# A change to a kernel

A Trainium2 kernel in Tile for eight cores. Each change is traced through the code before it is run; then its result is given, and at the end why.

## The inputs

From the reference program:

~~~python
kernel_name = 'mk_adaln_d1_jaxref_r8_807a4a'
~~~

The reference program's inputs, by name, type and shape, before any split over the cores:

~~~text
L0_attn_x: bfloat16 [16, 256, 128]
L0_attn_W_Q: bfloat16 [128, 128]
L0_attn_W_K: bfloat16 [128, 128]
L0_attn_W_V: bfloat16 [128, 128]
L0_attn_W_O: bfloat16 [128, 128]
L0_ffn_ln_w: bfloat16 [128]
L0_ffn_Wg: bfloat16 [128, 8]
L0_ffn_bg: bfloat16 [8]
L0_ffn_W1a: bfloat16 [8, 128, 512]
L0_ffn_b1a: bfloat16 [8, 512]
L0_ffn_W1b: bfloat16 [8, 128, 512]
L0_ffn_b1b: bfloat16 [8, 512]
L0_ffn_W2: bfloat16 [8, 512, 128]
L0_ffn_b2: bfloat16 [8, 128]
L0_c: bfloat16 [16, 128]
L0_wmod: bfloat16 [128, 768]
~~~

## The kernel

This version passes the check below.

~~~python
from contextlib import ExitStack
import numpy as np
import ml_dtypes
import concourse.bass as bass
import concourse.tile as tile
from concourse import mybir
F32, BF, F16 = mybir.dt.float32, mybir.dt.bfloat16, mybir.dt.float16
A = mybir.AluOpType
AX = mybir.AxisListType
AF = mybir.ActivationFunctionType
def input_shard_spec():
    eight = ("core_a", "core_b", "hbm")
    return {"L0_attn_x": (eight, None, None), "L0_c": (eight, None)}
def _tables():
    theta = 1.0 / 10000.0 ** (np.arange(0, 8, 2, dtype=np.float32) / 8)
    ang = np.outer(np.arange(256, dtype=np.float32), theta)
    ang = np.concatenate([ang, ang], -1)
    cos, sin = np.cos(ang).T, np.sin(ang).T
    tq = np.concatenate([cos, sin, cos, sin], 0)
    tk = np.concatenate([cos, cos, sin, sin], 0)
    return np.stack([np.tile(tq, (4, 1)), np.tile(tk, (4, 1))], 1).astype(np.float16)
def _selections():
    ident = np.eye(128, dtype=np.float32)
    flip = np.zeros((8, 8), np.float32)
    for i in range(4):
        flip[i + 4, i] = -1.0
        flip[i, i + 4] = 1.0
    plain = np.eye(8, dtype=np.float32)
    sel = np.zeros((2, 128, 512), np.float32)
    for h in range(16):
        g, j = divmod(h, 4)
        c0 = g * 128 + j * 32
        for side, parts in enumerate(((plain, flip, plain, flip), (plain, plain, flip, flip))):
            for k, part in enumerate(parts):
                sel[side, 8 * h : 8 * h + 8, c0 + 8 * k : c0 + 8 * k + 8] = part
    return np.concatenate([ident, sel[0], sel[1]], 1).astype(ml_dtypes.bfloat16)
def _masks():
    big = -1e30
    k = np.arange(32)[:, None, None]
    j = np.arange(4)[None, :, None]
    n = np.arange(128)[None, None, :]
    a1 = np.where(32 * j + k > n, big, 0.0)
    rep = np.tile(np.eye(32)[:, None, :], (1, 4, 1))
    oh = np.zeros((32, 4, 128))
    for g in range(4):
        oh[g, g, :] = -1.0
    one = np.concatenate([m.reshape(32, -1) for m in (a1[:, 0:1], rep, oh, a1[:, 1:])], 1)
    a2 = np.where(n > 32 * j + k, big, 0.0).reshape(32, -1)
    tiled = np.tile(one, (4, 1))
    return np.concatenate([tiled[:, 0:768], np.tile(a2, (4, 1)), tiled[:, 768:]], 1).astype(ml_dtypes.bfloat16)
def kernel(tc: tile.TileContext, ins: dict, outs: list) -> None:
    nc = tc.nc
    x_in, out = ins["L0_attn_x"], outs[0]
    V, S, G, T = nc.vector, nc.scalar, nc.gpsimd, nc.tensor
    SCALE = float(1.0 / np.sqrt(8.0))
    SPLIT = 4
    tab_d = nc.inline_tensor(_tables(), name="rope_tables")
    sel_d = nc.inline_tensor(_selections(), name="selections")
    msk_d = nc.inline_tensor(_masks(), name="masks")
    with tc.sbuf_pool(name="const", bufs=1) as C, tc.sbuf_pool(name="work", bufs=2) as W, tc.psum_pool(
        name="ps", bufs=2
    ) as PS, ExitStack() as order:
        EN = mybir.EngineType
        order.enter_context(tc.manual_schedule(engines={EN.PE}))
        def ring(name="r"):
            return PS.tile([128, 2, 512], F32, tag="r", bufs=3, name=name)
        def small(dt=F32, name="m"):
            return PS.tile([128, 512 if dt == F32 else 1024], dt, tag="m", bufs=2, name=name)
        x = C.tile([128, 2, 2, 128], BF, name="x")
        nc.sync.dma_start(out=x[:], in_=x_in.rearrange("b (p i) d -> p b i d", i=2))
        cT = C.tile([128, 2], BF, name="cT")
        S.dma_start(out=cT[:], in_=ins["L0_c"].rearrange("b d -> d b"))
        sel = C.tile([128, 1152], BF, name="sel")
        wqkvo = C.tile([128, 4, 128], BF, name="wqkvo")
        wmod = C.tile([128, 768], BF, name="wmod")
        S.dma_start(out=wqkvo[:, 0, :], in_=ins["L0_attn_W_Q"][:, :])
        nc.sync.dma_start(out=sel[:], in_=sel_d[:, :])
        S.dma_start(out=wmod[:, 0:256], in_=ins["L0_wmod"][:, 0:256])
        S.dma_start(out=wqkvo[:, 1, :], in_=ins["L0_attn_W_K"][:, :])
        tab = C.tile([128, 2, 256], F16, name="tab")
        nc.sync.dma_start(out=tab[:], in_=tab_d[:, :, :])
        msk = C.tile([128, 1664], BF, name="msk")
        nc.sync.dma_start(out=msk[:, 0:1408], in_=msk_d[:, 0:1408])
        nc.sync.dma_start(out=wmod[:, 256:768], in_=ins["L0_wmod"][:, 256:768])
        nc.sync.dma_start(out=wqkvo[:, 2, :], in_=ins["L0_attn_W_V"][:, :])
        nc.sync.dma_start(out=wqkvo[:, 3, :], in_=ins["L0_attn_W_O"][:, :])
        rep = msk[:, 128:256].rearrange("p (g n) -> p g n", g=4)
        oh = msk[:, 256:768].rearrange("p (g n) -> p g n", g=4)
        a2 = msk[:, 768:1280].rearrange("p (j n) -> p j n", j=4)
        a1 = [msk[:, 0:128]] + [msk[:, 1280 + 128 * k : 1408 + 128 * k] for k in range(3)]
        lnw = C.tile([128, 1], BF, name="lnw")
        nc.sync.dma_start(out=lnw[:], in_=ins["L0_ffn_ln_w"].rearrange("(d one) -> d one", one=1))
        wg = C.tile([128, 8], BF, name="wg")
        nc.sync.dma_start(out=wg[:], in_=ins["L0_ffn_Wg"][:, :])
        bg = C.tile([128, 8], BF, name="bg")
        nc.sync.dma_start(out=bg[:], in_=ins["L0_ffn_bg"][:].partition_broadcast(128))
        w1a = [C.tile([128, 512], BF, name=f"w1a{e}") for e in range(8)]
        w1b = [C.tile([128, 512], BF, name=f"w1b{e}") for e in range(8)]
        w2 = [C.tile([128, 4, 128], BF, name=f"w2{e}") for e in range(8)]
        b1a = C.tile([128, 8, 4], BF, name="b1a")
        b1b = C.tile([128, 8, 4], BF, name="b1b")
        b2 = C.tile([8, 128], BF, name="b2")
        nc.sync.dma_start(out=b1a[:], in_=ins["L0_ffn_b1a"].rearrange("e (p c) -> p e c", c=4))
        nc.sync.dma_start(out=b1b[:], in_=ins["L0_ffn_b1b"].rearrange("e (p c) -> p e c", c=4))
        nc.sync.dma_start(out=b2[:], in_=ins["L0_ffn_b2"][:, :])
        for e in range(8):
            nc.sync.dma_start(out=w1a[e][:], in_=ins["L0_ffn_W1a"][e])
            nc.sync.dma_start(out=w1b[e][:], in_=ins["L0_ffn_W1b"][e])
            nc.sync.dma_start(out=w2[e][:], in_=ins["L0_ffn_W2"][e].rearrange("(p c) d -> p c d", c=4))
        nc.sync.dma_start(out=msk[:, 1408:1664], in_=msk_d[:, 1408:1664])
        S.preload_act_table_set("exp_and_others")
        wz = C.tile([128, 512], BF, name="wz")
        V.memset(wz[:], 0.0)
        pwz = small(name="pwz")
        def warm(p, n):
            for _ in range(n):
                T.matmul(p[:, 0:512], wz[:, 0:128], wz[:], start=True, stop=True, skip_group_check=True)
        warm(pwz, 10)
        ident = sel[:, 0:128]
        id16 = C.tile([128, 128], F16, name="id16")
        zero = C.tile([128, 1], F32, name="zero")
        one16 = C.tile([128, 1], F16, name="one16")
        V.memset(one16[:], 1.0)
        va = [C.tile([128, 2, 16, 9], F16, name=f"va{b}") for b in range(2)]
        mz = [C.tile([128, 256], BF, name=f"mz{b}") for b in range(2)]
        for b in range(2):
            G.memset(mz[b][:], 0.0)
            G.memset(va[b][:], 1.0)
        st = C.tile([128, 2, 2, 6], F32, name="st")
        mv = C.tile([128, 2, 2, 2], F32, name="mv")
        z = [C.tile([128, 2, 128], F16, name=f"z{b}") for b in range(2)]
        mhalf = C.tile([128, 2], F32, name="mhalf")
        V.memset(mhalf[:], -0.5)
        def rsqrt(dst, src, eps):
            V.tensor_scalar_add(dst, src, float(eps))
            G.tensor_tensor(dst, dst, mhalf[:], A.pow)
        def ln1(b):
            rs = W.tile([128, 2], F32, name="rs")
            for i in range(2):
                V.bn_stats(st[:, b, i, :], x[:, b, i, :])
            for i in range(2):
                V.bn_aggr(mv[:, b, i, :], st[:, b, i, :])
            rsqrt(rs[:], mv[:, b, :, 1], 1e-5)
            for i in range(2):
                V.tensor_scalar(z[b][:, i, :], x[:, b, i, :], mv[:, b, i, 0:1], rs[:, i : i + 1], A.subtract, A.mult)
        ln1(0)
        V.tensor_copy(id16[:], ident)
        cs = C.tile([128, 2], F32, name="cs")
        S.activation(cs[:], cT[:], AF.Exp, scale=-1.0)
        V.tensor_scalar_add(cs[:], cs[:], 1.0)
        V.reciprocal(cs[:], cs[:])
        sc = C.tile([128, 2], F16, name="sc")
        V.tensor_mul(sc[:], cs[:], cT[:])
        scb = C.tile([128, 2, 128], F16, name="scb")
        G.tensor_copy(scb[:], sc[:].unsqueeze(2).to_broadcast([128, 2, 128]))
        pm = small(name="pm")
        for k in range(2):
            T.matmul(pm[:, 2 * k : 2 * k + 2], wmod[:, k * 128 : (k + 1) * 128], sc[:], start=k == 0, stop=k == 1, skip_group_check=True)
        mT = C.tile([128, 4], F32, name="modT")
        V.tensor_copy(mT[:, 0:2], pm[:, 0:2])
        V.tensor_scalar_add(mT[:, 2:4], pm[:, 2:4], 1.0)
        ln1(1)
        wqk = C.tile([128, 2, 512], BF, name="wqk")
        p = ring("pw")
        for i in range(2):
            T.matmul(p[:, i, :], wqkvo[:, i, :], sel[:, 128 + 512 * i : 640 + 512 * i], start=True, stop=True)
        for i in range(2):
            S.copy(wqk[:, i, :], p[:, i, :])
        h1 = [C.tile([128, 256], F16, name=f"h1{b}") for b in range(2)]
        qt = [C.tile([128, 4, 256], F16, name=f"qt{b}") for b in range(2)]
        kt = [C.tile([128, 4, 256], F16, name=f"kt{b}") for b in range(2)]
        def h1_of(b):
            pz = small(F16, "pz")
            for i in range(2):
                T.transpose(pz[:, i * 128 : (i + 1) * 128], z[b][:, i, :], id16[:])
            dst = h1[b][:].rearrange("d (p i) -> d i p", i=2)
            src = pz[:, 0:256].rearrange("d (i p) -> d i p", i=2)
            if b == 0:
                V.tensor_scalar(dst, src, mT[:, 2 + b : 3 + b], mT[:, b : b + 1], A.mult, A.add)
            else:
                S.activation(dst, src, AF.Identity, bias=mT[:, b : b + 1], scale=mT[:, 2 + b : 3 + b])
        def proj(b, side):
            p = ring("pqk")
            for g in range(4):
                T.matmul(p[:, g // 2, (g % 2) * 256 : (g % 2) * 256 + 256], wqk[:, side, g * 128 : (g + 1) * 128], h1[b][:], start=g % 2 == 0, stop=g % 2 == 1, skip_group_check=True)
            return p[:].rearrange("p k (g s) -> p (k g) s", g=2)
        def tabb(side, lo, hi):
            return tab[:, side : side + 1, lo:hi].to_broadcast([128, 4, hi - lo])
        def rope(dst, src, side, lo, hi):
            V.tensor_tensor(dst[:, :, lo:hi], src[:, :, lo:hi], tabb(side, lo, hi), A.mult)
        def p1_mm(b, slots, js):
            vs = {j: slots[j // 2 % len(slots)][:].rearrange("p j (g i t) -> p j g i t", g=4, i=2)[:, j % 2] for j in js}
            for g in range(4):
                for i in range(2):
                    for j in js:
                        r = slice(32 * j, 32 * j + 32)
                        T.matmul(vs[j][:, g, i, :], qt[b][r, g, i * 128 : (i + 1) * 128], kt[b][r, g, 0:64], start=g == 0 and i == 0, stop=False, skip_group_check=True)
            for c in range(2):
                for j in js:
                    r = slice(32 * j, 32 * j + 32)
                    T.matmul(vs[j][:, :, 0, 32 * c : 32 * c + 32], a1[c][r, :], rep[r, :, :], start=False, stop=c == 1, skip_group_check=True)
        def p1_max(b, h, slot, i):
            dst = mz[b][:].rearrange("p (j k) -> p j k", j=4)[:, 2 * h : 2 * h + 2, 0:8]
            src = slot[:].rearrange("p j (m t) -> p j m t", t=64)
            if i is not None:
                dst = dst.rearrange("p j (g i) -> p j g i", i=2)[:, :, :, i]
                src = slot[:].rearrange("p j (g i t) -> p j g i t", g=4, i=2)[:, :, :, i, :]
            V.tensor_reduce(dst, src, AX.X, A.max)
        def p1_half(b, h):
            slot = ring("p1")
            p1_mm(b, [slot], (2 * h, 2 * h + 1))
            p1_max(b, h, slot, None)
        mrow = [C.tile([128, 2, 128], BF, name=f"mrow{b}") for b in range(2)]
        def m_rows(b, i, bias):
            pt = small(BF, "pt")
            T.transpose(pt[:, 0:128], mz[b][:].rearrange("p (c i) -> p i c", i=2)[:, i, :], ident)
            V.tensor_scalar_add(mrow[b][:, i, :], pt[:, 0:128], bias)
        def p1_true(b):
            mview = mz[b][:].rearrange("p (j g i) -> p j g i", j=4, i=2)
            for i in range(2):
                for tb in range(i + 1):
                    for h in range(2):
                        p = ring("p1")
                        for g in range(4):
                            for jj in range(2):
                                r = slice(64 * h + 32 * jj, 64 * h + 32 * jj + 32)
                                T.matmul(p[:, jj, g * 128 : (g + 1) * 128], qt[b][r, g, i * 128 : (i + 1) * 128], kt[b][r, g, tb * 128 : (tb + 1) * 128], start=g == 0, stop=g == 3 and tb != i, skip_group_check=True)
                        if tb == i:
                            for jt in range(4):
                                for jj in range(2):
                                    r = slice(64 * h + 32 * jj, 64 * h + 32 * jj + 32)
                                    T.matmul(p[:, jj, :].rearrange("p (g n) -> p g n", g=4)[:, :, 32 * jt : 32 * jt + 32], a1[jt][r, :], rep[r, :, :], start=False, stop=jt == 3, skip_group_check=True)
                        dst = mview[:, 2 * h : 2 * h + 2, 0:4, i]
                        ms = W.tile([128, 2, 4], F32, name="ms")
                        V.tensor_reduce(ms[:], p[:].rearrange("p j (g t) -> p j g t", g=4), AX.X, A.max)
                        if tb == 0:
                            V.tensor_copy(dst, ms[:])
                        else:
                            V.tensor_tensor(dst, dst, ms[:], A.max)
        avs, o16 = {}, {}
        den = C.tile([128, 2, 2], F32, name="den")
        def fill(b, i, tb):
            slots = [ring("p2"), ring("p2")]
            for g in range(4):
                for j in range(4):
                    r = slice(32 * j, 32 * j + 32)
                    T.matmul(slots[j // 2][:, j % 2, g * 128 : (g + 1) * 128], kt[b][r, g, tb * 128 : (tb + 1) * 128], qt[b][r, g, i * 128 : (i + 1) * 128], start=g == 0, stop=False, skip_group_check=True)
            for g in range(4):
                for j in range(4):
                    r = slice(32 * j, 32 * j + 32)
                    T.matmul(slots[j // 2][:, j % 2, g * 128 : (g + 1) * 128], oh[r, g, :], mrow[b][r, i, :], start=False, stop=g == 3 and i != tb, skip_group_check=True)
            if i == tb:
                for c in range(4):
                    for j in range(4):
                        r = slice(32 * j, 32 * j + 32)
                        T.matmul(slots[j // 2][:, j % 2, :].rearrange("p (g n) -> p g n", g=4)[:, :, 32 * c : 32 * c + 32], a2[r, c, :], rep[r, :, :], start=False, stop=c == 3, skip_group_check=True)
            ps = []
            for h in range(2):
                pe = W.tile([128, 8, 128], BF, name="pe", bufs=6)
                S.activation(pe[:], slots[h][:].rearrange("p j (g s) -> p (j g) s", g=4), AF.Exp, scale=SCALE)
                ps.append(pe)
            return ps
        def values(b, i, tb, ps):
            if tb == 0:
                avs[i] = small(name="av")
            av = avs[i]
            T.matmul(av[:, 144:512], wz[:, 0:128], wz[:, 0:368], start=tb == 0, stop=False, skip_group_check=True)
            for h in range(2):
                for jj in range(2):
                    for g in range(4):
                        hd = 4 * g + 2 * h + jj
                        T.matmul(av[:, 9 * hd : 9 * hd + 9], ps[h][:, 4 * jj + g, :], va[b][:, tb, hd, :], start=False, stop=tb == i and h + jj + g == 5, skip_group_check=True)
            if tb == i:
                avv = av[:, 0:144].rearrange("p (h k) -> p h k", k=9)
                rd = W.tile([128, 16], F32, name="rd")
                V.reciprocal(rd[:], avv[:, :, 8])
                o = W.tile([128, 16, 8], F16, name="o")
                V.tensor_tensor(o[:], avv[:, :, 0:8], rd[:].unsqueeze(2).to_broadcast([128, 16, 8]), A.mult)
                V.tensor_reduce(den[:, b, i : i + 1], avv[:, :, 8], AX.X, A.max)
                o16[i] = o
        x1 = [C.tile([128, 2, 128], F32, name=f"x1{b}") for b in range(2)]
        xnT = C.tile([128, 2, 256], F16, name="xnT")
        wgt = [C.tile([128, 2, 8], F32, name=f"wgt{b}") for b in range(2)]
        w16 = [C.tile([128, 2, 8], F16, name=f"w16{b}") for b in range(2)]
        acc = [C.tile([128, 2, 128], F32, name=f"acc{b}") for b in range(2)]
        def out_t(b):
            po = small(F16, "po")
            for i in range(2):
                T.transpose(po[:, i * 128 : (i + 1) * 128], o16[i][:].rearrange("p h k -> p (h k)"), id16[:])
            oT = W.tile([128, 256], F16, name="oT")
            (S.copy if b else V.tensor_copy)(oT[:], po[:, 0:256])
            return oT
        def out_proj(b, oT):
            ov_ = oT[:].rearrange("d (p i) -> d i p", i=2)
            px = small(name="px")
            for i in range(2):
                T.matmul(px[:, i * 128 : (i + 1) * 128], ov_[:, i, :], wo[:, b, :], start=i == 0, stop=False, skip_group_check=True)
                T.matmul(px[:, i * 128 : (i + 1) * 128], ident, x[:, b, i, :], start=False, stop=i == 1, skip_group_check=True)
            return px
        def ln2(b, px):
            pv = px[:, 0:256].rearrange("p (i d) -> p i d", i=2)
            st2 = W.tile([128, 2, 6], F32, name="st2")
            mv2 = W.tile([128, 2, 2], F32, name="mv2")
            r2 = W.tile([128, 2], F32, name="r2")
            y = W.tile([128, 2, 128], F32, name="y")
            h = W.tile([128, 2, 128], F16, name="h")
            ss = W.tile([128, 2], F32, name="ss")
            xn = W.tile([128, 2, 128], F16, name="xn")
            for i in range(2):
                V.bn_stats(st2[:, i, :], pv[:, i, :])
            for i in range(2):
                V.bn_aggr(mv2[:, i, :], st2[:, i, :])
            rsqrt(r2[:], mv2[:, :, 1], 1e-5)
            for i in range(2):
                V.scalar_tensor_tensor(y[:, i, :], pv[:, i, :], mv2[:, i, 0:1], cb1[:, b, :], A.subtract, A.mult)
            S.copy(x1[b][:], pv)
            yield
            for i in range(2):
                V.scalar_tensor_tensor(h[:, i, :], y[:, i, :], r2[:, i : i + 1], sb[:, b, :], A.mult, A.add)
            for i in range(2):
                sq = W.tile([128, 128], F16, name="sq")
                V.scalar_tensor_tensor(sq[:], h[:, i, :], 1.0, h[:, i, :], A.mult, A.mult, accum_out=ss[:, i : i + 1])
            rsqrt(ss[:], ss[:], 128.0 * float(np.finfo(np.float32).eps))
            yield
            for i in range(2):
                V.tensor_scalar(xn[:, i, :], h[:, i, :], ss[:, i : i + 1], None, A.mult)
            yield
            pt = small(F16, "pxn")
            for i in range(2):
                T.transpose(pt[:, i * 128 : (i + 1) * 128], xn[:, i, :], id16[:])
            V.tensor_scalar(xnT[:, b, :], pt[:, 0:256], lnw2[:], None, A.mult)
            yield
        wT = [C.tile([8, 256], F16, name=f"wT{b}") for b in range(2)]
        def router(b):
            pl = small(name="pl")
            for i in range(2):
                T.matmul(pl[:, 8 * i : 8 * i + 8], xnT[:, b, i * 128 : (i + 1) * 128], wg[:], start=i == 0, stop=i == 1, skip_group_check=True)
            lg = W.tile([128, 2, 8], F32, name="lg")
            top = W.tile([128, 2, 8], F32, name="top")
            nv = W.tile([128, 2], F32, name="nv")
            ex = W.tile([128, 2, 8], F32, name="ex")
            V.tensor_tensor(lg[:], pl[:, 0:16].rearrange("p (i e) -> p i e", i=2), bg[:].unsqueeze(1).to_broadcast([128, 2, 8]), A.add)
            for i in range(2):
                V.max(top[:, i, :], lg[:, i, :])
            V.tensor_tensor(nv[:], top[:, :, 0], top[:, :, 1], A.add)
            V.scalar_tensor_tensor(ex[:], nv[:].unsqueeze(2).to_broadcast([128, 2, 8]), -0.5, lg[:], A.mult, A.add)
            S.activation(ex[:], ex[:], AF.Tanh, bias=zero[:])
            yield
            V.tensor_scalar(ex[:], ex[:], 0.5, 0.5, A.mult, A.add)
            for i in range(2):
                V.scalar_tensor_tensor(wgt[b][:, i, :], lg[:, i, :], top[:, i, 1:2], ex[:, i, :], A.is_ge, A.mult)
            V.tensor_copy(w16[b][:], wgt[b][:])
            yield
        def gates_t(b):
            pw = small(F16, "pw")
            for i in range(2):
                T.transpose(pw[0:8, i * 128 : (i + 1) * 128], w16[b][:, i, :], id16[:])
            S.copy(wT[b][:], pw[0:8, 0:256])
        def add_bias(b):
            pb = small(name="pb")
            for i in range(2):
                T.matmul(pb[:, i * 128 : (i + 1) * 128], wT[b][:, i * 128 : (i + 1) * 128], b2[:], start=i == 0, stop=i == 1, skip_group_check=True)
            bt = W.tile([128, 2, 128], F32, name="bt")
            S.copy(bt[:], pb[:, 0:256].rearrange("p (i d) -> p i d", i=2))
            G.tensor_tensor(acc[b][:], acc[b][:], bt[:], A.add)
        h1_of(0)
        pq = proj(0, 0)
        rope(qt[0], pq, 0, 0, 256)
        pk = proj(0, 1)
        rope(kt[0], pk, 1, 0, 64)
        h1_of(1)
        s0 = [ring("p1"), ring("p1")]
        p1_mm(0, s0, (0, 1, 2, 3))
        rope(kt[0], pk, 1, 64, 256)
        p1_max(0, 0, s0[0], 0)
        p1_max(0, 1, s0[1], 0)
        p1_max(0, 0, s0[0], 1)
        modb = C.tile([128, 2, 4, 128], F32, name="modb")
        def modulation(b):
            pmb = small(name="pmb")
            warm(pmb, 1)
            T.matmul(pmb[:], scb[:, b, :], wmod[:, 256:768], start=True, stop=True)
            S.copy(modb[:, b, :, :], pmb[:].rearrange("p (k d) -> p k d", k=4))
        qk1 = [C.tile([128, 4, 256], F16, name=f"qk1{k}") for k in range(2)]
        pq1 = proj(1, 0)
        S.copy(qk1[0][:], pq1)
        pvo = small(name="pvo")
        warm(pvo, 2)
        T.matmul(pvo[:, 0:128], wqkvo[:, 2, :], ident, start=True, stop=False, skip_group_check=True)
        T.matmul(pvo[:, 128:256], wqkvo[:, 3, :], ident, start=False, stop=True, skip_group_check=True)
        wv = C.tile([128, 128], BF, name="wv")
        S.copy(wv[:], pvo[:, 0:128])
        woT = C.tile([128, 128], F32, name="woT")
        S.copy(woT[:], pvo[:, 128:256])
        def vals(b):
            pv = small(name="pv")
            warm(pv, 1)
            for i in range(2):
                T.matmul(pv[:, i * 128 : (i + 1) * 128], h1[b][:, i * 128 : (i + 1) * 128], wv[:], start=i == 0, stop=i == 1, skip_group_check=True)
            S.copy(va[b][:, :, :, 0:8], pv[:, 0:256].rearrange("p (q h i) -> p q h i", q=2, h=16))
        BIAS = float(72.0 / SCALE)
        m_rows(0, 0, BIAS)
        p1_max(0, 1, s0[1], 1)
        modulation(0)
        pk1 = proj(1, 1)
        S.copy(qk1[1][:], pk1)
        P = {(0, 0): fill(0, 0, 0)}
        m_rows(0, 1, BIAS)
        V.tensor_tensor(qt[1][:], qk1[0][:], tabb(0, 0, 256), A.mult)
        V.tensor_tensor(kt[1][:], qk1[1][:], tabb(1, 0, 256), A.mult)
        vals(0)
        ga = C.tile([128, 2, 128], F32, name="ga")
        gb = C.tile([128, 2, 128], F32, name="gb")
        wo = C.tile([128, 2, 128], F16, name="wo")
        def clamp(E, dst, raw, nm):
            pos = C.tile([128, 2, 128], F32, name=nm + "pos")
            hi = C.tile([128, 2, 128], F32, name=nm + "hi")
            lo = C.tile([128, 2, 128], F32, name=nm + "lo")
            E.tensor_scalar(pos[:], raw, 0.0, 0.5, A.is_ge, A.mult)
            E.tensor_scalar(hi[:], raw, 0.25, -0.25, A.max, A.add)
            E.tensor_scalar(lo[:], raw, -0.25, 0.25, A.min, A.add)
            E.tensor_scalar(pos[:], pos[:], 1.0, -0.25, A.mult, A.add)
            E.tensor_tensor(hi[:], hi[:], lo[:], A.add)
            E.tensor_tensor(dst[:], hi[:], pos[:], A.add)
        order.enter_context(tc.manual_schedule(engines={EN.DVE, EN.Activation}))
        p1_half(1, 0)
        vals(1)
        modulation(1)
        p1_half(1, 1)
        P[0, 1] = fill(0, 1, 0)
        values(0, 0, 0, P[0, 0])
        for i in range(2):
            m_rows(1, i, BIAS)
        P[0, 2] = fill(0, 1, 1)
        values(0, 1, 0, P[0, 1])
        clamp(V, ga, modb[:, :, 0, :], "ga")
        for b in range(2):
            G.tensor_tensor(wo[:, b, :], woT[:], ga[:, b, :], A.mult)
        cb1 = C.tile([128, 2, 128], F16, name="cb1")
        sb = C.tile([128, 2, 128], F16, name="sb")
        G.tensor_scalar(cb1[:], modb[:, :, 2, :], 1.0, None, A.add)
        G.tensor_copy(sb[:], modb[:, :, 1, :])
        lnw2 = C.tile([128, 1], F32, name="lnw2")
        G.tensor_scalar(lnw2[:], lnw[:], float(np.sqrt(128.0)), None, A.mult)
        P[1, 0] = fill(1, 0, 0)
        values(0, 1, 1, P[0, 2])
        P[1, 1] = fill(1, 1, 0)
        oT0 = out_t(0)
        values(1, 0, 0, P[1, 0])
        l0 = ln2(0, out_proj(0, oT0))
        next(l0)
        P[1, 2] = fill(1, 1, 1)
        next(l0)
        values(1, 1, 0, P[1, 1])
        next(l0)
        values(1, 1, 1, P[1, 2])
        S.activation(zero[:], wz[:, 0:1], AF.Silu)
        next(l0)
        oT1 = out_t(1)
        clamp(G, gb, modb[:, :, 3, :], "gb")
        wgb = [[C.tile([128, 2, 128], F32, name=f"wgb{b}{k}") for k in range(1 + b)] for b in range(2)]
        t1 = [C.tile([128, 2, 128], F32, name=f"t1{b}") for b in range(2)]
        mine = [C.tile([128, 2, 128], BF, name=f"mine{b}") for b in range(2)]
        def ab_mm(e, c, lo, n):
            p = ring("ab")
            xs = xnT[:].rearrange("p b s -> p (b s)")[:, lo : lo + n]
            T.matmul(p[:, 0, 0:n], w1a[e][:].rearrange("p (f c) -> p c f", c=4)[:, c, :], xs, start=True, stop=True)
            T.matmul(p[:, 1, 0:n], w1b[e][:].rearrange("p (f c) -> p c f", c=4)[:, c, :], xs, start=True, stop=True)
            return p
        def ab_glu(p, e, c, n, keep=None):
            s_ = W.tile([128, 512], F16, name="s_", bufs=3)
            S.activation(s_[:, 0:n], p[:, 0, 0:n], AF.Silu, bias=b1a[:, e, c : c + 1])
            u_ = W.tile([128, 512], F16, name="u_", bufs=8) if keep is None else keep[c]
            V.scalar_tensor_tensor(u_[:, 0:n], p[:, 1, 0:n], b1b[:, e, c : c + 1], s_[:, 0:n], A.add, A.mult)
            return u_
        def gate_rows(b, e, k):
            G.tensor_tensor(wgb[b][k][:], gb[:, b : b + 1, :].to_broadcast([128, 2, 128]), wgt[b][:, :, e : e + 1].to_broadcast([128, 2, 128]), A.mult)
        def residual(b):
            G.tensor_tensor(t1[b][:], acc[b][:], gb[:, b : b + 1, :].to_broadcast([128, 2, 128]), A.mult)
            G.tensor_tensor(t1[b][:], t1[b][:], x1[b][:], A.add)
        def down(py, e, us, bs, cs_):
            nt = 2 * len(bs)
            for q in range(nt):
                for c in cs_:
                    T.matmul(py[:, q * 128 : (q + 1) * 128], us[c][:, q * 128 : (q + 1) * 128], w2[e][:, c, :], start=q + c == 0, stop=q == nt - 1 and c == 3, skip_group_check=True)
        def join(e, py, bs, on_act):
            for k, b in enumerate(bs):
                src = py[:, 256 * k : 256 * k + 256].rearrange("p (i d) -> p i d", i=2)
                first_ = e == 0 and b == 0 or e == SPLIT and b == 1
                yw = acc[b] if first_ else W.tile([128, 2, 128], F32, name="yw", bufs=4)
                kind = ends.get((e, b))
                if kind is not None:
                    V.tensor_tensor(yw[:], src, wgb[b][kind][:], A.mult)
                    if kind == 0:
                        V.tensor_tensor(mine[b][:], yw[:], t1[b][:], A.add)
                    else:
                        G.tensor_tensor(t1[b][:], t1[b][:], yw[:], A.add)
                    continue
                if b in on_act:
                    for i in range(2):
                        S.activation(yw[:, i, :], src[:, i, :], AF.Copy, scale=wgt[b][:, i, e : e + 1])
                else:
                    V.tensor_tensor(yw[:], src, wgt[b][:, :, e : e + 1].to_broadcast([128, 2, 128]), A.mult)
                if not first_:
                    G.tensor_tensor(acc[b][:], acc[b][:], yw[:], A.add)
        carry = [C.tile([128, 256], F16, name=f"carry{c}") for c in range(4)]
        def run(items, hooks={}, todo=None, hold=False, begun=()):
            begun = list(begun)
            def at(item, k):
                for f in hooks.get((item, k), ()):
                    f()
            for item, (e, lo, n, bs, on_act) in enumerate(items):
                us, last = [], item == len(items) - 1
                for c in range(4):
                    p = begun.pop(0) if begun else ab_mm(e, c, lo, n)
                    us.append(ab_glu(p, e, c, n, carry if last and hold else None))
                    at(item, c)
                    if c == 1 and todo:
                        py, rest_, e_, us_, bs_, act_ = todo
                        down(py, e_, us_, bs_, rest_)
                        join(e_, py, bs_, act_)
                        at(item, "join")
                if hold and last:
                    return e, us, bs, on_act
                py = small(name="py")
                down(py, e, us, bs, (0, 1))
                at(item, "down")
                todo = (py, (2, 3), e, us, bs, on_act)
            py, rest_, e_, us_, bs_, act_ = todo
            down(py, e_, us_, bs_, rest_)
            join(e_, py, bs_, act_)
        ends = {(7, 0): 0, (SPLIT - 2, 1): 1, (SPLIT - 1, 1): 0}
        first = [(e, 0, 256, (0,), (0,) if e % 2 else ()) for e in range(SPLIT)]
        both = [(e, 0, 512, (0, 1), (1,)) for e in range(SPLIT, 8)]
        rest = [(e, 256, 256, (1,), (1,)) for e in range(SPLIT)]
        flag = C.tile([1, 1], mybir.dt.int32, name="flag")
        def unsafe():
            bad = C.tile([128, 4], F16, name="bad")
            V.tensor_scalar(bad[:], den[:].rearrange("p b i -> p (b i)"), 1e36, None, A.is_gt)
            pf = small(name="pf")
            T.matmul(pf[0:1, 0:4], one16[:], bad[:], start=True, stop=True)
            V.tensor_reduce(flag[:], pf[0:1, 0:4], AX.X, A.max)
        begun = [ab_mm(*first[0][:1], c, *first[0][1:3]) for c in range(2)]
        l1 = ln2(1, out_proj(1, oT1))
        r0 = router(0)
        step = lambda g: (lambda: next(g))
        next(l1)
        next(r0)
        held = run(
            first,
            {
                (0, 1): [step(l1)],
                (0, 2): [step(r0)],
                (0, 3): [step(l1)],
                (0, "down"): [unsafe],
                (1, 1): [step(l1)],
                (2, 3): [lambda: gates_t(0)],
            },
            hold=True,
            begun=begun,
        )
        every = [C.tile([128, 8, 256], BF, name=f"every{b}") for b in range(2)]
        ov = out.rearrange("(r b) (p i) d -> b p r (i d)", b=2, i=2)
        nb = len(both)
        def finish(cc, held):
            def send(b):
                cc.remote_dma_broadcast_einops(every[b][:], mine[b][:].rearrange("p i d -> p (i d)"), remote_sem=cc.sems[b], repeat="R p f -> S p R f")
            run(
                both + rest,
                {
                    (0, 1): [step(r1)],
                    (0, 3): [step(r1)],
                    (1, 1): [lambda: gates_t(1)],
                    (1, 3): [lambda: add_bias(0)],
                    (2, 1): [lambda: add_bias(1), lambda: gate_rows(0, 7, 0)],
                    (nb - 1, 3): [lambda: residual(0)],
                    (nb, "join"): [lambda: send(0)],
                    (nb + 1, 0): [lambda: gate_rows(1, SPLIT - 1, 0), lambda: gate_rows(1, SPLIT - 2, 1)],
                    (nb + 2, 2): [lambda: residual(1)],
                },
                (small(name="py"), (0, 1, 2, 3), *held),
            )
            send(1)
        with tc.collective(replica_groups=[list(range(8))], shared_outs=[every[0][:], every[1][:]], sems=2) as cc:
            reg = nc.values_load(flag[0:1, 0:1], min_val=0, max_val=512)
            with tc.If(reg == 0, preferred_fallthrough_block=True) as safe:
                r1 = router(1)
                finish(cc, held)
            with safe.Else():
                for b in range(2):
                    p1_true(b)
                    for i in range(2):
                        m_rows(b, i, 0.0)
                    for i in range(2):
                        for tb in range(i + 1):
                            values(b, i, tb, fill(b, i, tb))
                    for _ in ln2(b, out_proj(b, out_t(b))):
                        pass
                for _ in router(0):
                    pass
                gates_t(0)
                r1 = router(1)
                finish(cc, run(first, hold=True))
            for b in range(2):
                cc.wait_inc(cc.sems[b], 16, acquire=[every[b][:]])
        for b in range(2):
            for k in range(2):
                (nc.sync, nc.scalar)[k * b].dma_start(out=ov[b, :, 4 * k : 4 * k + 4], in_=every[b][:, 4 * k : 4 * k + 4, :])
~~~

## The check

Each version is built for the chip and then run in the instruction-level simulator with its race detector on. The run must end, and the outputs must be finite and agree with the reference within bounds. A version can fail by a data race, a semaphore race, a deadlock, NaN or inf, wrong values, a read of memory that it has not written, or a refusal by the build. The simulator fills memory that was never written with NaN and refuses most reads of bytes that still belong to an earlier tile. Tile gives a tile its slot at its first write; tiles of one tag take their slots in the order in which the code first writes them, while other ready work may be reordered; a deadlock over slots is found when the kernel is built. The race detector takes semaphore waits and drains, with what follows from them, as order. Queue order serves between TensorE's matmuls and transposes, except in the row-tile case below; on another engine it does not order a compute instruction's write after an earlier compute instruction's read, whatever the distance. It also counts as data races, when nothing orders them, two engines on one PSUM bank and 32-partition quadrant, reads included; two matmuls from different row tiles of one tiling mode into one bank and quadrant; and two Pool instructions in which different Q7 cores both read or both write the same 16 partitions, the cores being counted from each operand's start partition. A wait on an engine's compute instruction covers its earlier compute instructions. Most reads of SBUF or PSUM bytes last written under another tensor's name are refused, padding included.

## Change 1, to the kernel above

~~~diff
--- before.py
+++ after.py
@@ -313,7 +313,6 @@
             rsqrt(r2[:], mv2[:, :, 1], 1e-5)
             for i in range(2):
                 V.scalar_tensor_tensor(y[:, i, :], pv[:, i, :], mv2[:, i, 0:1], cb1[:, b, :], A.subtract, A.mult)
-            S.copy(x1[b][:], pv)
             yield
             for i in range(2):
                 V.scalar_tensor_tensor(h[:, i, :], y[:, i, :], r2[:, i : i + 1], sb[:, b, :], A.mult, A.add)
@@ -321,6 +320,7 @@
                 sq = W.tile([128, 128], F16, name="sq")
                 V.scalar_tensor_tensor(sq[:], h[:, i, :], 1.0, h[:, i, :], A.mult, A.mult, accum_out=ss[:, i : i + 1])
             rsqrt(ss[:], ss[:], 128.0 * float(np.finfo(np.float32).eps))
+            S.copy(x1[b][:], pv)
             yield
             for i in range(2):
                 V.tensor_scalar(xn[:, i, :], h[:, i, :], ss[:, i : i + 1], None, A.mult)
@@ -328,6 +328,7 @@
             pt = small(F16, "pxn")
             for i in range(2):
                 T.transpose(pt[:, i * 128 : (i + 1) * 128], xn[:, i, :], id16[:])
+            yield
             V.tensor_scalar(xnT[:, b, :], pt[:, 0:256], lnw2[:], None, A.mult)
             yield
         wT = [C.tile([8, 256], F16, name=f"wT{b}") for b in range(2)]
@@ -335,6 +336,7 @@
             pl = small(name="pl")
             for i in range(2):
                 T.matmul(pl[:, 8 * i : 8 * i + 8], xnT[:, b, i * 128 : (i + 1) * 128], wg[:], start=i == 0, stop=i == 1, skip_group_check=True)
+            yield
             lg = W.tile([128, 2, 8], F32, name="lg")
             top = W.tile([128, 2, 8], F32, name="top")
             nv = W.tile([128, 2], F32, name="nv")
@@ -344,6 +346,7 @@
                 V.max(top[:, i, :], lg[:, i, :])
             V.tensor_tensor(nv[:], top[:, :, 0], top[:, :, 1], A.add)
             V.scalar_tensor_tensor(ex[:], nv[:].unsqueeze(2).to_broadcast([128, 2, 8]), -0.5, lg[:], A.mult, A.add)
+            yield
             S.activation(ex[:], ex[:], AF.Tanh, bias=zero[:])
             yield
             V.tensor_scalar(ex[:], ex[:], 0.5, 0.5, A.mult, A.add)
@@ -355,14 +358,18 @@
             pw = small(F16, "pw")
             for i in range(2):
                 T.transpose(pw[0:8, i * 128 : (i + 1) * 128], w16[b][:, i, :], id16[:])
+            yield
             S.copy(wT[b][:], pw[0:8, 0:256])
+            yield
         def add_bias(b):
             pb = small(name="pb")
             for i in range(2):
                 T.matmul(pb[:, i * 128 : (i + 1) * 128], wT[b][:, i * 128 : (i + 1) * 128], b2[:], start=i == 0, stop=i == 1, skip_group_check=True)
+            yield
             bt = W.tile([128, 2, 128], F32, name="bt")
             S.copy(bt[:], pb[:, 0:256].rearrange("p (i d) -> p i d", i=2))
             G.tensor_tensor(acc[b][:], acc[b][:], bt[:], A.add)
+            yield
         h1_of(0)
         pq = proj(0, 0)
         rope(qt[0], pq, 0, 0, 256)
@@ -483,109 +490,119 @@
             for q in range(nt):
                 for c in cs_:
                     T.matmul(py[:, q * 128 : (q + 1) * 128], us[c][:, q * 128 : (q + 1) * 128], w2[e][:, c, :], start=q + c == 0, stop=q == nt - 1 and c == 3, skip_group_check=True)
-        def join(e, py, bs, on_act):
-            for k, b in enumerate(bs):
-                src = py[:, 256 * k : 256 * k + 256].rearrange("p (i d) -> p i d", i=2)
-                first_ = e == 0 and b == 0 or e == SPLIT and b == 1
-                yw = acc[b] if first_ else W.tile([128, 2, 128], F32, name="yw", bufs=4)
-                kind = ends.get((e, b))
-                if kind is not None:
-                    V.tensor_tensor(yw[:], src, wgb[b][kind][:], A.mult)
-                    if kind == 0:
-                        V.tensor_tensor(mine[b][:], yw[:], t1[b][:], A.add)
-                    else:
-                        G.tensor_tensor(t1[b][:], t1[b][:], yw[:], A.add)
-                    continue
-                if b in on_act:
-                    for i in range(2):
-                        S.activation(yw[:, i, :], src[:, i, :], AF.Copy, scale=wgt[b][:, i, e : e + 1])
+        def gate(e, py, bs, k, act):
+            b = bs[k]
+            src = py[:, 256 * k : 256 * k + 256].rearrange("p (i d) -> p i d", i=2)
+            first_ = e == 0 and b == 0 or e == SPLIT and b == 1
+            yw = acc[b] if first_ else W.tile([128, 2, 128], F32, name="yw", bufs=4)
+            kind = ends.get((e, b))
+            if kind is not None:
+                V.tensor_tensor(yw[:], src, wgb[b][kind][:], A.mult)
+                if kind == 0:
+                    V.tensor_tensor(mine[b][:], yw[:], t1[b][:], A.add)
                 else:
-                    V.tensor_tensor(yw[:], src, wgt[b][:, :, e : e + 1].to_broadcast([128, 2, 128]), A.mult)
-                if not first_:
-                    G.tensor_tensor(acc[b][:], acc[b][:], yw[:], A.add)
+                    G.tensor_tensor(t1[b][:], t1[b][:], yw[:], A.add)
+                return
+            if act:
+                for i in range(2):
+                    S.activation(yw[:, i, :], src[:, i, :], AF.Copy, scale=wgt[b][:, i, e : e + 1])
+            else:
+                V.tensor_tensor(yw[:], src, wgt[b][:, :, e : e + 1].to_broadcast([128, 2, 128]), A.mult)
+            if not first_:
+                G.tensor_tensor(acc[b][:], acc[b][:], yw[:], A.add)
         carry = [C.tile([128, 256], F16, name=f"carry{c}") for c in range(4)]
-        def run(items, hooks={}, todo=None, hold=False, begun=()):
+        steps = [(e, 0, 256, (0,)) for e in range(SPLIT)] + [(e, 0, 512, (0, 1)) for e in range(SPLIT, 8)] + [(e, 256, 256, (1,)) for e in range(SPLIT)]
+        us = {}
+        def slots(lo, hi, hooks, begun=()):
             begun = list(begun)
-            def at(item, k):
-                for f in hooks.get((item, k), ()):
+            pys = {}
+            for k in range(lo, hi):
+                m, c = divmod(k, 4)
+                e, at, n, bs = steps[m]
+                p = begun.pop(0) if begun else ab_mm(e, c, at, n)
+                us[k] = ab_glu(p, e, c, n, carry if m == SPLIT - 1 else None)
+                for q in (4, 6):
+                    d = k - q
+                    if d >= 0 and d % 4 == 0:
+                        finish_step(d // 4, (q - 4, q - 3), pys)
+                for f in hooks.get(k, ()):
                     f()
-            for item, (e, lo, n, bs, on_act) in enumerate(items):
-                us, last = [], item == len(items) - 1
-                for c in range(4):
-                    p = begun.pop(0) if begun else ab_mm(e, c, lo, n)
-                    us.append(ab_glu(p, e, c, n, carry if last and hold else None))
-                    at(item, c)
-                    if c == 1 and todo:
-                        py, rest_, e_, us_, bs_, act_ = todo
-                        down(py, e_, us_, bs_, rest_)
-                        join(e_, py, bs_, act_)
-                        at(item, "join")
-                if hold and last:
-                    return e, us, bs, on_act
-                py = small(name="py")
-                down(py, e, us, bs, (0, 1))
-                at(item, "down")
-                todo = (py, (2, 3), e, us, bs, on_act)
-            py, rest_, e_, us_, bs_, act_ = todo
-            down(py, e_, us_, bs_, rest_)
-            join(e_, py, bs_, act_)
+                d = k - 7
+                if d >= 0 and d % 4 == 0:
+                    gates_of(d // 4, pys, True)
+            if hi == 4 * len(steps):
+                for q in (0, 2):
+                    finish_step(len(steps) - 1, (q, q + 1), pys)
+                gates_of(len(steps) - 1, pys, True)
+        def finish_step(m, cs_, pys):
+            e, at, n, bs = steps[m]
+            if cs_[0] == 0:
+                pys[m] = small(name="py")
+            down(pys[m], e, [us[4 * m + c] for c in range(4)] if cs_[0] else [us[4 * m + c] for c in range(2)], bs, cs_)
+            if cs_[0]:
+                gates_of(m, pys, False)
+        def on_act(m, k):
+            return len(steps[m][3]) == 2 and k == 1 or len(steps[m][3]) == 1 and m % 2 == 0
+        def gates_of(m, pys, act):
+            e, at, n, bs = steps[m]
+            for k in range(len(bs)):
+                if on_act(m, k) and (e, bs[k]) not in ends:
+                    if act:
+                        gate(e, pys[m], bs, k, True)
+                elif not act:
+                    gate(e, pys[m], bs, k, False)
         ends = {(7, 0): 0, (SPLIT - 2, 1): 1, (SPLIT - 1, 1): 0}
-        first = [(e, 0, 256, (0,), (0,) if e % 2 else ()) for e in range(SPLIT)]
-        both = [(e, 0, 512, (0, 1), (1,)) for e in range(SPLIT, 8)]
-        rest = [(e, 256, 256, (1,), (1,)) for e in range(SPLIT)]
         flag = C.tile([1, 1], mybir.dt.int32, name="flag")
         def unsafe():
             bad = C.tile([128, 4], F16, name="bad")
             V.tensor_scalar(bad[:], den[:].rearrange("p b i -> p (b i)"), 1e36, None, A.is_gt)
+            yield
             pf = small(name="pf")
             T.matmul(pf[0:1, 0:4], one16[:], bad[:], start=True, stop=True)
+            yield
             V.tensor_reduce(flag[:], pf[0:1, 0:4], AX.X, A.max)
-        begun = [ab_mm(*first[0][:1], c, *first[0][1:3]) for c in range(2)]
-        l1 = ln2(1, out_proj(1, oT1))
-        r0 = router(0)
-        step = lambda g: (lambda: next(g))
-        next(l1)
-        next(r0)
-        held = run(
-            first,
-            {
-                (0, 1): [step(l1)],
-                (0, 2): [step(r0)],
-                (0, 3): [step(l1)],
-                (0, "down"): [unsafe],
-                (1, 1): [step(l1)],
-                (2, 3): [lambda: gates_t(0)],
-            },
-            hold=True,
-            begun=begun,
+            yield
+        def ahead(n):
+            return [ab_mm(0, c, 0, 256) for c in range(n)]
+        def step(g):
+            return lambda: next(g)
+        begun = ahead(2)
+        l1, r0, r1, ok, g0 = ln2(1, out_proj(1, oT1)), router(0), router(1), unsafe(), gates_t(0)
+        L, R0, R1, U, G0 = step(l1), step(r0), step(r1), step(ok), step(g0)
+        R0()
+        slots(
+            0,
+            16,
+            {0: [L], 1: [L], 2: [R0], 3: [L, R0], 4: [R0], 5: [U], 6: [L], 7: [L], 8: [U], 9: [U, G0], 10: [G0, R1], 11: [R1], 12: [R1], 14: [R1]},
+            begun,
         )
         every = [C.tile([128, 8, 256], BF, name=f"every{b}") for b in range(2)]
         ov = out.rearrange("(r b) (p i) d -> b p r (i d)", b=2, i=2)
-        nb = len(both)
-        def finish(cc, held):
+        def finish(cc):
             def send(b):
                 cc.remote_dma_broadcast_einops(every[b][:], mine[b][:].rearrange("p i d -> p (i d)"), remote_sem=cc.sems[b], repeat="R p f -> S p R f")
-            run(
-                both + rest,
+            G1, B0, B1 = step(gates_t(1)), step(add_bias(0)), step(add_bias(1))
+            slots(
+                16,
+                48,
                 {
-                    (0, 1): [step(r1)],
-                    (0, 3): [step(r1)],
-                    (1, 1): [lambda: gates_t(1)],
-                    (1, 3): [lambda: add_bias(0)],
-                    (2, 1): [lambda: add_bias(1), lambda: gate_rows(0, 7, 0)],
-                    (nb - 1, 3): [lambda: residual(0)],
-                    (nb, "join"): [lambda: send(0)],
-                    (nb + 1, 0): [lambda: gate_rows(1, SPLIT - 1, 0), lambda: gate_rows(1, SPLIT - 2, 1)],
-                    (nb + 2, 2): [lambda: residual(1)],
+                    17: [G1],
+                    18: [G1],
+                    19: [B0, lambda: gate_rows(0, 7, 0)],
+                    20: [B0],
+                    21: [B1],
+                    22: [B1],
+                    32: [lambda: residual(0)],
+                    35: [lambda: send(0)],
+                    37: [lambda: gate_rows(1, SPLIT - 1, 0), lambda: gate_rows(1, SPLIT - 2, 1)],
+                    43: [lambda: residual(1)],
                 },
-                (small(name="py"), (0, 1, 2, 3), *held),
             )
             send(1)
         with tc.collective(replica_groups=[list(range(8))], shared_outs=[every[0][:], every[1][:]], sems=2) as cc:
             reg = nc.values_load(flag[0:1, 0:1], min_val=0, max_val=512)
             with tc.If(reg == 0, preferred_fallthrough_block=True) as safe:
-                r1 = router(1)
-                finish(cc, held)
+                finish(cc)
             with safe.Else():
                 for b in range(2):
                     p1_true(b)
@@ -594,13 +611,13 @@
                     for i in range(2):
                         for tb in range(i + 1):
                             values(b, i, tb, fill(b, i, tb))
-                    for _ in ln2(b, out_proj(b, out_t(b))):
-                        pass
-                for _ in router(0):
+                    for g in (ln2(b, out_proj(b, out_t(b))), router(b)):
+                        for _ in g:
+                            pass
+                for _ in gates_t(0):
                     pass
-                gates_t(0)
-                r1 = router(1)
-                finish(cc, run(first, hold=True))
+                slots(0, 16, {})
+                finish(cc)
             for b in range(2):
                 cc.wait_inc(cc.sems[b], 16, acquire=[every[b][:]])
         for b in range(2):
~~~

### Trace

1. Hunks in order.
 - ln2: `S.copy(x1[b][:], pv)` moves one section later, and a `yield` is put between the `pxn` transposes and the `xnT[:, b, :]` write.
 - router: yields after the `pl` matmuls and after `ex`.
 - gates_t and add_bias: both become generators with two yields each.
 - `join`/`run` are replaced by `gate`, `slots`, `finish_step`, `on_act` and `gates_of`, driven by a slot number k from 0 to 47. PSUM tags "m" (2 buffers) and "r" (3 buffers) are touched.
 - `unsafe` becomes a generator with three yields.
 - The hook tables, `finish` and the Else branch are rewritten.

2. The x1 move. `px` must live until its last reader. For b=0, the tag "m" tiles come in the order po0, av(1,0), px0, av(1,1). px0 is read by `S.copy(x1...)` in the second `next(l0)`, which stands before `values(1, 1, 0, ...)`. av(1,1) takes the slot that av(1,0) has left. No trouble there.

3. The new yield in ln2. Sections now end as follows: (1) after y; (2) after ss and the x1 copy; (3) after xn; (4) after the transposes into `pt`; (5) after `V.tensor_scalar(xnT[:, b, :], pt[:, 0:256], lnw2[:], None, A.mult)`. Five resumptions are therefore needed, where four were needed before. How many does each user give?
 - l1: `L` stands at k = 0, 1, 3, 6, 7, which is five. The xnT[:, 1, :] write falls at k=7.
 - Else: `for _ in g: pass` drains the generator.
 - l0: `next(l0)` appears after `l0 = ln2(0, out_proj(0, oT0))`, after `P[1, 2] = fill(1, 1, 1)`, after `values(1, 1, 0, P[1, 1])`, and after `S.activation(zero[:], wz[:, 0:1], AF.Silu)`. That is four.

4. Does the diff add a fifth `next(l0)`? The lines between the hunk at -355 and the hunk at -483 are unchanged. The offset on entering the latter is +7, which matches the added lines: ln2 +1, router +2, gates_t +2, add_bias +2. Later, `l1, r0, r1, ok, g0 = ...` and the steps L, R0, R1, U, G0 do not name l0. So l0 stops after its transposes, and the write of `xnT[:, 0, :]` for b=0 is never emitted ahead of the main path.

5. Who else writes xnT[:, 0, :]? `xnT = C.tile([128, 2, 256], F16, name="xnT")` has no memset. Its only writer is ln2. l1 writes index 1 at k=7. The Else branch writes index 0, but only when the flag is nonzero, and later in the code.

6. Who reads it? `begun = ahead(2)` calls `ab_mm(0, c, 0, 256)`, whose `xs` is xnT flat columns 0 to 255, that is xnT[:, 0, :]. This is the moving operand of the first W1a and W1b matmuls. Next, `R0()` runs `T.matmul(pl[:, 0:8], xnT[:, 0, 0:128], wg[:], ...)`. Both come before any write of the tile. The bytes are unwritten, so TensorE reads memory with no writer. At ahead(2) the tile as a whole has had no first write either. This is a definite read of never-written memory on every schedule.

7. Could something earlier, at build time, stop it instead? Slots of tag "m" in PE order: px1, pl0, py0 (k=4), pxn1 (k=6), py1 (k=8), pf (k=8), pw (k=9), pl1 (k=10), py2 (k=12).
 - px1 is last read at k=1; pl0 is read at k=2.
 - py0 is completed at k=6 and gated at k=7 on ScalarE, since `on_act(0, 0)` is true. pxn1 is read at k=7.
 - py1 is completed at k=10 and read at once by VectorE. pf is read at k=9, before pw is written.
 - pw is read and py1 is gated before pl1 takes a slot at k=10.
 No more than two are live at a time, so there is no cycle.

8. From k=16: py3 runs 16 to 18 and pw1 runs 17 to 18. pb0 is written at 19 and read at 20; py4 starts at 20, in the second slot. pb1 is written at 21, after the pb0 read, and read at 22. py4 is gated at 22 and 23, and py5 starts at 24. `pys` is local to each call: m=3 starts at k=16 inside the second call, and m=2's last access is at k=15 inside the first, so no KeyError follows.

9. Other generator counts: router has four yields, with R0 called once directly and at k = 2, 3, 4, and R1 at 10, 11, 12, 14. unsafe has three yields and U stands at 5, 8, 9. G0 stands at 9 and 10; G1, B0 and B1 are called twice each. No StopIteration is raised. l0 alone is short.

10. Tail order. `residual(0)` at k=32 follows the e=6 gate for b=0 at k=30. mine[0] is produced at k=34 and sent at k=35. `residual(1)` at k=43 follows the m=8 gate at 39 and the m=9 gate at 42, and the m=10 end at 46 adds into t1[1]. wgb[1] is written at 37. These are consistent.

11. Carry: the u tiles of step 3 are the `carry` tiles in both branches. In the Else branch `us[12..15]` is rewritten to the same tiles, after the safe branch has been traced. The u_ tag has 8 buffers, and step m's tiles are last used by k = 4m+6, so there is room.

12. Weighing. The one certain fault is the missing fifth resumption of l0: xnT[:, 0, :] is read by the first expert matmuls and the router with no prior write. NaN further on would be only a consequence, since the read itself comes first. A builder refusal of a tile read before its first write is the other form this could take, and the printed lines do not settle which. The forecast is a failure by a read of unwritten memory.

Verdict before the run: it reads memory that it has not written, or goes out of bounds (chance of passing: 3 in 100).

### Result

The version read memory that it had not written, or went out of bounds.

~~~text
concourse.bass_interp.WorkerFailure: Worker process crashed during simulation: 1 (exit code 1), 2 (exit code 1), 3 (exit code 1), 4 (exit code 1), 5 (exit code 1), 6 (exit code 1), 7 (exit code 1), 8 (exit code 1)
Worker 1 raised RuntimeError: Attempt to read data for sbuf tensor xnT_266 (id: 74) accessed memory that's uninitialized
(The other workers' errors are in this exception's `raised`, and on stderr.)
~~~

## Trying a fix

Steps 3 to 6 found it: worker 1's `xnT_266` is `xnT`, lacking a fifth `next(l0)`. Resuming after `out_t(1)` keeps the new split. Likewise, `B1` at 22 reads `acc[1]` before its first write at 23 and loses the bias; 24 follows that write.

~~~diff
--- before.py
+++ after.py
@@ -465,4 +465,5 @@
         next(l0)
         oT1 = out_t(1)
+        next(l0)
         clamp(G, gb, modb[:, :, 3, :], "gb")
         wgb = [[C.tile([128, 2, 128], F32, name=f"wgb{b}{k}") for k in range(1 + b)] for b in range(2)]
@@ -592,5 +593,5 @@
                     20: [B0],
                     21: [B1],
-                    22: [B1],
+                    24: [B1],
                     32: [lambda: residual(0)],
                     35: [lambda: send(0)],
~~~

`xnT[:, 0, :]` is now written before `ahead(2)`, and `acc[1]` before its bias is added. The m tag holds: `po1` follows av(1,1) while `pxn` is live, and `px1` follows `pxn`. Later `pb1` lives from 21 to 24; `py5` takes the slot of `py4`, gated at 23, and `py6` comes at 28. The generator counts match. A further hidden fault in the rewritten schedule is the remaining risk. Chance of passing: 88 in 100.

The patched version passed the check.

The run confirms that with both hunks the reads on the arm that ran are in order and the slots hold; the patched version was not run on a chip. It cures the fault: `xnT[:, 0, :]` is written before its readers. The `[B1]` hunk was not run alone, so its need rests on the code. It gives up little: `pb1` holds its slot until 24. By the code, the fifth `next(l0)` could stand anywhere between the fourth and `ahead(2)`.

## Why change 1 failed

The rule that decides the case is that bytes are written before they are read; it comes from the check. Before the change, four sections in `ln2` met four calls of `next(l0)`, so the write of the first half was emitted ahead of its readers, and `add_bias(1)` stood after the e=4 join.

The second fault, which no run showed by itself, falls under the same rule: an accumulator needs its first write before anything is added into it. A chip would be harmed: by the code no instruction ahead of the `If` writes `xnT[:, 0, :]`, so the experts and router would use stale SBUF bytes.

The trace in hindsight. Steps 3 to 6 decided it: five sections, four resumptions, and readers ahead of any write.

Step 12, "The one certain fault is the missing fifth resumption", is false: by the code there are two. Step 8 had the numbers, "py4 is gated at 22 and 23" and `pb1` read at 22, yet missed that the gate at 23 is the first write of `acc[1]` (`e == SPLIT and b == 1`). Step 10's "These are consistent" covers the later tail and did not look at that add. The patched version has neither fault.

Step 12 left open whether the builder would refuse first; the first run shows that the simulator raised the error.

To carry over. When a change adds a `yield` to a generator that is stepped by hand, recount the `next` calls of every user, those in unchanged lines included. When hook slots are renumbered, check that each accumulation falls after the slot that first writes its accumulator.
